# A change to a kernel

A Trainium2 kernel in Tile for eight cores. Each change is traced through the code before it is run; then its result is given, and at the end why.

## The inputs

From the reference program:

~~~python
kernel_name = 'mk_seq_postln_d2_jaxref_r8_36e66a'
~~~

The reference program's inputs, by name, type and shape, before any split over the cores:

~~~text
L0_attn_x: bfloat16 [4, 512, 512]
L0_attn_Wqkv: bfloat16 [512, 384]
L0_attn_bqkv: bfloat16 [384]
L0_attn_Wo: bfloat16 [128, 512]
L0_attn_bo: bfloat16 [512]
L0_ffn_gate_w: bfloat16 [2048, 512]
L0_ffn_gate_scale: bfloat16 [2048, 1]
L0_ffn_up_w: bfloat16 [2048, 512]
L0_ffn_up_scale: bfloat16 [2048, 1]
L0_ffn_down_w: bfloat16 [512, 2048]
L0_ffn_down_scale: bfloat16 [512, 1]
L1_attn_Wqkv: bfloat16 [512, 384]
L1_attn_bqkv: bfloat16 [384]
L1_attn_Wo: bfloat16 [128, 512]
L1_attn_bo: bfloat16 [512]
L1_ffn_w1: bfloat16 [1376, 512]
L1_ffn_w2: bfloat16 [1376, 512]
L1_ffn_w3: bfloat16 [512, 1376]
~~~

## The kernel

This version passes the check below.

~~~python
import math
import concourse.bass as bass
from concourse import mybir
from concourse.masks import make_identity
A = mybir.AluOpType
AF = mybir.ActivationFunctionType
AX = mybir.AxisListType
BF = mybir.dt.bfloat16
F32 = mybir.dt.float32
I16 = mybir.dt.int16
I32 = mybir.dt.int32
EIGHT = ("core_a", "core_b", "hbm")
NF4 = [-1.0, -0.6961928009986877, -0.5250730514526367, -0.39491748809814453, -0.28444138169288635,
       -0.18477343022823334, -0.09105003625154495, 0.0, 0.07958029955625534, 0.16093020141124725,
       0.24611230194568634, 0.33791524171829224, 0.44070982933044434, 0.5626170039176941,
       0.7229568362236023, 1.0]
BOUNDS = [(a + b) * 0.5 for a, b in zip(NF4[:-1], NF4[1:])]
NSCALE = 32766.0
def _bf(v):
    import numpy as np
    u = np.array([v], np.float32).view(np.uint32).astype(np.uint64)
    u = ((u + 0x7FFF + ((u >> 16) & 1)) >> 16) << 16
    return float(u.astype(np.uint32).view(np.float32)[0])
def _chain(codes):
    steps, acc = [], 0.0
    for c in codes:
        d = _bf(_bf(c) - acc)
        steps.append(d)
        acc = _bf(acc + d)
    return steps
def input_shard_spec():
    return {
        "L0_attn_x": (("core_a", "core_b"), None, None),
        "L0_ffn_gate_w": (EIGHT, None),
        "L0_ffn_gate_scale": (EIGHT, None),
        "L0_ffn_up_w": (EIGHT, None),
        "L0_ffn_up_scale": (EIGHT, None),
        "L0_ffn_down_w": (None, EIGHT),
        "L1_ffn_w1": (None, EIGHT),
        "L1_ffn_w2": (None, EIGHT),
        "L1_ffn_w3": (EIGHT, None),
    }
def kernel(tc, ins, outs):
    nc = tc.nc
    E = mybir.EngineType
    with tc.sbuf_pool(name="cst", bufs=1) as cp, tc.sbuf_pool(name="wk", bufs=2) as wk, tc.sbuf_pool(name="hp", bufs=1) as hp, \
            tc.psum_pool(name="ps", bufs=2) as ps, \
            tc.manual_schedule(engines={E.PE, E.Activation, E.DVE, E.Pool, E.SP}):
        _body(tc, nc, ins, outs, cp, wk, hp, ps)
def _body(tc, nc, ins, outs, cp, wk, hp, ps):
    V, S, P, T = nc.vector, nc.scalar, nc.gpsimd, nc.tensor
    pair0 = (V.partition_id() // 2) * 2
    out = outs[0][:, :, :].rearrange("b s d -> (b s) d")
    G = [list(range(8))]
    SC = 1.0 / math.sqrt(128.0)
    def ct(shape, dt, name):
        return cp.tile(shape, dt, name=name)
    def bank(tag, dt=F32):
        return ps.tile([128, 512] if dt == F32 else [128, 1024], dt, name=tag, tag=tag)
    xa = ct([128, 4, 512], BF, "xa")
    x_d = ins["L0_attn_x"][0, :, :].rearrange("(h p j) c -> p h (j c)", h=2, p=128, j=2)
    xv = xa[:].rearrange("p (h j) c -> p h (j c)", h=2)
    gw = ct([128, 2, 512], BF, "gw")
    uw = ct([128, 2, 512], BF, "uw")
    dw = ct([128, 4, 256], BF, "dw")
    wqkv = [ct([128, 4, 384], BF, f"wqkv{l}") for l in range(2)]
    wo = [ct([128, 512], BF, f"wo{l}") for l in range(2)]
    bqkv = [ct([128, 3], BF, f"bqkv{l}") for l in range(2)]
    bob = [ct([128, 512], BF, f"bob{l}") for l in range(2)]
    gsc = ct([128, 3, 4], BF, "gsc")
    nf = ct([128, 33, 64], BF, "nf")
    part = ct([128, 4], F32, "part")
    pall = ct([128, 8, 4], F32, "pall")
    wz = ct([128, 128], BF, "wz")
    V.memset(wz[:], 0.0)
    def warm(n, tag="o"):
        pt = bank(tag)
        for _ in range(n):
            T.matmul(pt[:], lhsT=wz[:], rhs=wz[:].unsqueeze(1).to_broadcast([128, 4, 128]), start=True, stop=True)
    zero = ct([128, 1], F32, "zero")
    junk = ct([128, 1], BF, "junk")
    guT = [ct([128, 2, 4, 128], BF, f"guT{j}") for j in range(2)]
    guA = [ct([128, 8, 2, 4, 128], BF, f"guA{j}") for j in range(2)]
    dT = ct([128, 2, 512], BF, "dT")
    dA = ct([128, 8, 2, 512], BF, "dA")
    w12A = ct([128, 8, 1376], BF, "w12A")
    w3A = ct([128, 8, 11, 64], BF, "w3A")
    kv = ct([128, 512], BF, "kv")
    kvA = ct([128, 8, 512], BF, "kvA")
    yo = [ct([128, 512], BF, f"yo{i}") for i in range(2)]
    g0 = guA[0][:].rearrange("p r m c h -> p (r m c h)")
    yA = [g0[:, 4096 * i:4096 * (i + 1)].rearrange("p (r d) -> p r d", r=8) for i in range(2)]
    shared = [pall, guA[0], guA[1], dA, w12A, w3A, kvA]
    with tc.collective(replica_groups=G, shared_outs=[t[:] for t in shared], sems=10) as cc:
        P.memset(nf[:, 10:11, :], 0.0)
        P.memset(nf[:, 21:22, :], 0.0)
        P.memset(nf[:, 32:33, :], 0.0)
        P.memset(gsc[:, 0:2, 2:4], 0.0)
        w3T = ct([128, 11, 64], BF, "w3T")
        P.memset(w3T[96:128, 10, :], 0.0)
        mhalf = ct([128, 1], F32, "mhalf")
        P.memset(mhalf[:], -0.5)
        ident = ct([128, 128], BF, "ident")
        make_identity(nc, ident[:])
        ones = ct([128, 128], F32, "ones")
        P.memset(ones[:], 1.0)
        V.memset(zero[:], 0.0)
        bqf = [ct([128, 3], F32, f"bqf{l}") for l in range(2)]
        sp = ct([128, 3, 4], F32, "sp")
        sn = ct([128, 3, 4], F32, "sn")
        def load_wqkv(l):
            nc.sync.dma_start(out=wqkv[l][:], in_=ins[f"L{l}_attn_Wqkv"][:, :].rearrange("(k p) f -> p k f", p=128))
        def load_wo(l):
            nc.sync.dma_start(out=wo[l][:], in_=ins[f"L{l}_attn_Wo"][:, :])
            nc.sync.dma_start(out=bob[l][:], in_=ins[f"L{l}_attn_bo"][:].unsqueeze(0).to_broadcast([128, 512]))
        def load_b(l, eng):
            with nc.allow_non_contiguous_dma(reason="small bias"):
                eng.dma_start(out=bqkv[l][:], in_=ins[f"L{l}_attn_bqkv"][:].rearrange("(k p) -> p k", p=128))
        nc.sync.dma_start(out=gw[:], in_=ins["L0_ffn_gate_w"][:, :].rearrange("(j p) d -> p j d", p=128))
        nc.sync.dma_start(out=uw[:], in_=ins["L0_ffn_up_w"][:, :].rearrange("(j p) d -> p j d", p=128))
        nc.sync.dma_start(out=dw[:], in_=ins["L0_ffn_down_w"][:, :].rearrange("(b p) h -> p b h", p=128))
        half = nc.sync.partition_id() % 2
        nc.sync.dma_start(out=xv[:, 0:1, :], in_=x_d[:, bass.ds(half, 1), :])
        nc.sync.dma_start(out=xv[:, 1:2, :], in_=x_d[:, bass.ds(1 - half, 1), :])
        load_wqkv(0)
        with nc.allow_non_contiguous_dma(reason="small scales"):
            S.dma_start(out=gsc[:, 0, 0:2], in_=ins["L0_ffn_gate_scale"][:, :].rearrange("(j p) o -> p (j o)", p=128))
            S.dma_start(out=gsc[:, 1, 0:2], in_=ins["L0_ffn_up_scale"][:, :].rearrange("(j p) o -> p (j o)", p=128))
            S.dma_start(out=gsc[:, 2, 0:4], in_=ins["L0_ffn_down_scale"][:, :].rearrange("(j p) o -> p (j o)", p=128))
        load_b(0, S)
        load_wo(0)
        for w, key in ((0, "L1_ffn_w1"), (1, "L1_ffn_w2")):
            src = ins[key][:, :]
            nc.sync.dma_start(out=nf[:, 11 * w:11 * w + 10, :], in_=src[0:1280, :].rearrange("(p t) d -> p t d", t=10))
            nc.sync.dma_start(out=nf[0:96, 11 * w + 10, :], in_=src[1280:1376, :])
        w3f = ins["L1_ffn_w3"][:, :].rearrange("(pr two) h -> pr (two h)", two=2)
        for g in range(4):
            n = min(704, 2752 - 704 * g)
            nc.sync.dma_start(out=nf[32 * g:32 * g + 32, 22:33, :].rearrange("p a b -> p (a b)")[:, 0:n],
                              in_=w3f[:, 704 * g:704 * g + n])
        load_b(1, nc.sync)
        load_wqkv(1)
        load_wo(1)
        def evac_bias(dst, src, bias, eng):
            if eng == "s":
                S.activation(out=dst, in_=src, func=AF.Identity, bias=bias)
            else:
                V.tensor_scalar(out=dst, in0=src, scalar1=bias, scalar2=None, op0=A.add)
        def copy(dst, src, eng):
            if eng == "s":
                S.activation(out=dst, in_=src, func=AF.Copy)
            else:
                V.tensor_copy(dst, src)
        sems = list(cc.sems)
        def bcast(dst, src, rep, sizes=None):
            s = sems.pop(0)
            inc = cc.remote_dma_broadcast_einops(dst, src, remote_sem=s, repeat=rep, sizes=sizes)
            cc.wait_inc(s, inc, acquire=[dst])
        am = ct([128, 33], F32, "am")
        rv = ct([128, 33], F32, "rv")
        actq, finals = [], []
        def fillA(n):
            for _ in range(n):
                if actq:
                    actq.pop(0)()
        def absmax(c):
            s = slice(11 * c, 11 * c + 11)
            V.tensor_reduce(out=am[:, s], in_=nf[:, s, :], axis=AX.X, op=A.max, apply_absolute_value=True)
            V.tensor_scalar(out=rv[:, s], in0=am[:, s], scalar1=1e-30, scalar2=1.0 / NSCALE, op0=A.max, op1=A.mult)
            V.reciprocal(rv[:, s], rv[:, s])
        nis, done = {}, [0, 0, 0]
        def scale_in(c):
            nis[c] = wk.tile([128, 704], I16, name="ni")
            def one(t):
                S.activation(out=nis[c][:, t * 64:(t + 1) * 64], in_=nf[:, 11 * c + t, :], func=AF.Copy, scale=rv[:, 11 * c + t:11 * c + t + 1])
                done[c] += 1
            actq.extend([lambda t=t: one(t) for t in range(11)])
        def nf4(c, dst):
            while done[c] < 11:
                fillA(1)
            ni = nis[c]
            neg = list(zip(range(6, -1, -1), _chain(NF4[6::-1])))
            pos = list(zip(range(7, 15), _chain(NF4[8:])))
            nacc = pacc = None
            for k in range(8):
                if k == 3 and finals:
                    finals.pop()()
                if k < 7:
                    i, d = neg[k]
                    t = wk.tile([128, 704], BF, name="nt", bufs=5)
                    V.tensor_scalar(out=t[:], in0=ni[:], scalar1=BOUNDS[i] * NSCALE, scalar2=d, op0=A.is_le, op1=A.mult)
                    if nacc is None:
                        nacc = t
                    else:
                        a2 = wk.tile([128, 704], BF, name="na")
                        (V if k < 2 else P).tensor_tensor(out=a2[:], in0=nacc[:], in1=t[:], op=A.add)
                        nacc = a2
                    yield 255 if k != 1 else 690
                i, d = pos[k]
                t = wk.tile([128, 704], BF, name="pa") if pacc is None else wk.tile([128, 704], BF, name="pt", bufs=1)
                V.tensor_scalar(out=t[:], in0=ni[:], scalar1=BOUNDS[i] * NSCALE, scalar2=d, op0=A.is_gt, op1=A.mult)
                if pacc is None:
                    pacc = t
                else:
                    a2 = wk.tile([128, 704], BF, name="pa")
                    V.tensor_tensor(out=a2[:], in0=pacc[:], in1=t[:], op=A.add)
                    pacc = a2
                yield 690
            sm = wk.tile([128, 704], BF, name="nsum")
            P.tensor_tensor(out=sm[:], in0=pacc[:], in1=nacc[:], op=A.add)
            def one(t):
                S.activation(out=dst(t), in_=sm[:, t * 64:(t + 1) * 64], func=AF.Copy, scale=am[:, 11 * c + t:11 * c + t + 1])
            finals.append(lambda: actq.extend([lambda t=t: one(t) for t in range(11)]))
        wq = [ct([128, 11, 64], BF, f"wq{c}") for c in range(3)]
        w3q = wq[2]
        wT = {}
        def finish12(c, t0, n):
            if t0 == 0:
                wT[c] = wk.tile([64, 1376], BF, name="wT")
            pt = bank("tp", BF)
            cols = 0
            for t in range(t0, t0 + n):
                r = 128 if t < 10 else 96
                T.transpose(pt[0:64, cols:cols + r], wq[c][0:r, t, :], ident[0:r, 0:r])
                cols += r
            S.activation(out=wT[c][:, t0 * 128:t0 * 128 + cols], in_=pt[0:64, 0:cols], func=AF.Copy)
        def send12(c):
            finish12(c, 0, 8)
            finish12(c, 8, 3)
            bcast(w12A[:, 4 * c:4 * c + 4, :], wT[c][:], "R (i q) f -> S (R q) i f", {"i": 4, "q": 16})
        def scatter3():
            wT[2] = w3o = wk.tile([64, 1376], BF, name="wT")
            w3qf = w3q[:].rearrange("p a b -> p (a b)")
            for g, f0, n, odd, h0 in ((0, 0, 704, 0, 0), (1, 0, 672, 0, 704), (1, 672, 32, 1, 0), (2, 0, 704, 1, 32), (3, 0, 640, 1, 736)):
                nc.sync.dma_start(out=w3o[odd:64:2, h0:h0 + n], in_=w3qf[32 * g:32 * g + 32, f0:f0 + n])
        def finish3():
            pt = bank("tp", BF)
            w3o = wT[2]
            w3p = w3o[:, 0:1280].rearrange("o (p t) -> o t p", t=10)
            for t in range(11):
                if t < 10:
                    T.transpose(pt[:, t * 64:(t + 1) * 64], w3p[:, t, :], ident[0:64, 0:64])
                else:
                    T.transpose(pt[0:96, t * 64:(t + 1) * 64], w3o[:, 1280:1376], ident[0:64, 0:64])
            S.activation(out=w3T[:, 0:10, :].rearrange("p a b -> p (a b)"), in_=pt[:, 0:640], func=AF.Copy)
            S.activation(out=w3T[0:96, 10, :], in_=pt[0:96, 640:704], func=AF.Copy)
            bcast(w3A[:].rearrange("p r t o -> p r (t o)"), w3T[:].rearrange("p t o -> p (t o)"), "R p f -> S p R f")
        def nf4_all():
            for c in range(3):
                yield from nf4(c, lambda t, c=c: wq[c][:, t, :])
                if c == 0:
                    scale_in(2)
        gen = nf4_all()
        def fill(budget):
            while budget > 0:
                c = next(gen, None)
                if c is None:
                    return
                budget -= c
        def flat(t):
            return t.rearrange("p a b -> p (a b)")
        scr = hp.tile([128, 1024], BF, name="da")
        S.activation(out=scr[:], in_=flat(gw[:]), func=AF.Abs, accum_out=part[:, 0:1])
        V.tensor_reduce(out=part[:, 1:2], in_=flat(uw[:]), axis=AX.X, op=A.add, apply_absolute_value=True)
        scr2 = hp.tile([128, 1024], BF, name="db")
        S.activation(out=scr2[:, 0:512], in_=flat(dw[:, 0:2, :]), func=AF.Abs, accum_out=part[:, 2:3])
        V.tensor_reduce(out=part[:, 3:4], in_=flat(dw[:, 2:4, :]), axis=AX.X, op=A.add, apply_absolute_value=True)
        bcast(pall[:], part[:], "R p k -> S p R k")
        V.tensor_copy(sp[:], gsc[:])
        V.tensor_scalar(out=sn[:], in0=gsc[:], scalar1=-1.0, scalar2=None, op0=A.mult)
        V.tensor_copy(bqf[0][:], bqkv[0][:])
        xT = ct([128, 4, 512], BF, "xT")
        warm(10)
        pts = [bank("tp", BF) for _ in range(2)]
        for h in range(2):
            for c in range(4):
                for k in range(2 * h, 2 * h + 2):
                    T.transpose(pts[c // 2][:, (c % 2) * 512 + k * 128: (c % 2) * 512 + (k + 1) * 128], xa[:, k, c * 128:(c + 1) * 128], ident[:])
            if h == 0:
                warm(3)
        for c in range(4):
            copy(xT[:, c, :], pts[c // 2][:, (c % 2) * 512:(c % 2 + 1) * 512], "vs"[c % 2])
        KT = ct([128, 512], BF, "KT0")
        QT = [ct([128, 256], BF, f"QT{l}") for l in range(2)]
        V0 = ct([128, 4, 128], BF, "V0")
        qp = bank("u")
        for c in range(4):
            T.matmul(qp[:, 0:256], lhsT=wqkv[0][:, c, 0:128], rhs=xT[:, c, 0:256], start=c == 0, stop=c == 3)
        red = ct([128, 4], F32, "red")
        V.tensor_reduce(out=red[:], in_=pall[:].rearrange("p r k -> p k r"), axis=AX.X, op=A.add)
        V.tensor_tensor(out=red[:, 2:3], in0=red[:, 2:3], in1=red[:, 3:4], op=A.add)
        tp = bank("o")
        T.matmul(tp[:, 0:3], lhsT=ones[:], rhs=red[:, 0:3], start=True, stop=True)
        kp = bank("g")
        for c in range(4):
            T.matmul(kp[:], lhsT=wqkv[0][:, c, 128:256], rhs=xT[:, c, :], start=c == 0, stop=c == 3)
        thr = ct([128, 2, 3], F32, "thr")
        k7 = 0.7 / (2048.0 * 512.0)
        V.tensor_scalar(out=thr[:, 0, :], in0=tp[:, 0:3], scalar1=k7, scalar2=None, op0=A.mult)
        V.tensor_scalar(out=thr[:, 1, :], in0=tp[:, 0:3], scalar1=-k7, scalar2=None, op0=A.mult)
        def ternary(dst_p, dst_n, src, m, col):
            V.tensor_scalar(out=dst_p, in0=src, scalar1=thr[:, 0, m:m + 1], scalar2=sp[:, m, col:col + 1], op0=A.is_gt, op1=A.mult)
            V.tensor_scalar(out=dst_n, in0=src, scalar1=thr[:, 1, m:m + 1], scalar2=sn[:, m, col:col + 1], op0=A.is_lt, op1=A.mult)
        tern = {}
        def gu_tern(j, m):
            a = wk.tile([128, 512], BF, name="ta")
            b = wk.tile([128, 512], BF, name="tb")
            ternary(a[:], b[:], (gw, uw)[m][:, j, :], m, j)
            tern[j, m] = a, b
        def gu_trans(j, m):
            a, b = tern[j, m]
            pt = bank("tp")
            for c in range(4):
                T.matmul(pt[:, c * 128:(c + 1) * 128], lhsT=a[:, c * 128:(c + 1) * 128], rhs=ident[:], start=True, stop=False)
                T.matmul(pt[:, c * 128:(c + 1) * 128], lhsT=b[:, c * 128:(c + 1) * 128], rhs=ident[:], start=False, stop=True)
            S.activation(out=guT[j][:, m, :, :].rearrange("p a b -> p (a b)"), in_=pt[:], func=AF.Copy)
        def gu_send(j):
            bcast(guA[j][:].rearrange("p r m c h -> p r (m c h)"), guT[j][:].rearrange("p m c h -> p (m c h)"),
                  "R p f -> S p R f")
        da = hp.tile([128, 4, 256], BF, name="da")
        db = hp.tile([128, 4, 256], BF, name="db")
        def d_tern(b4):
            ternary(da[:, b4, :], db[:, b4, :], dw[:, b4, :], 2, b4)
        def d_trans():
            for j in range(2):
                pt = bank("tp")
                for b4 in range(4):
                    T.matmul(pt[:, b4 * 128:(b4 + 1) * 128], lhsT=da[:, b4, j * 128:(j + 1) * 128], rhs=ident[:], start=True, stop=False)
                    T.matmul(pt[:, b4 * 128:(b4 + 1) * 128], lhsT=db[:, b4, j * 128:(j + 1) * 128], rhs=ident[:], start=False, stop=True)
                S.activation(out=dT[:, j, :], in_=pt[:], func=AF.Copy)
            bcast(dA[:].rearrange("p r j o -> p r (j o)"), dT[:].rearrange("p j o -> p (j o)"), "R p f -> S p R f")
        def bias_row(l):
            bp = bank("o")
            T.matmul(bp[:], lhsT=bqkv[l][:, 2:3].to_broadcast([128, 128]), rhs=wo[l][:], start=True, stop=True)
            b = ct([128, 512], F32, f"bo{l}")
            V.tensor_tensor(out=b[:], in0=bp[:], in1=bob[l][:], op=A.add)
            return b
        def scores(l, i, keys):
            sc = bank("o")
            T.matmul(sc[:], lhsT=QT[l][:, i * 128:(i + 1) * 128], rhs=keys, start=True, stop=True)
            nm = wk.tile([128, 1], F32, name=f"nm{i}")
            mx = wk.tile([128, 1], F32, name=f"mx{i}")
            V.tensor_reduce(out=mx[:], in_=sc[:], axis=AX.X, op=A.max)
            V.tensor_scalar(out=nm[:], in0=mx[:], scalar1=-SC, scalar2=None, op0=A.mult)
            pr = hp.tile([128, 512], BF, name=f"pr{i}")
            sm = wk.tile([128, 1], F32, name=f"sm{i}")
            S.activation(out=pr[:], in_=sc[:], func=AF.Exp, bias=nm[:], scale=SC, accum_out=sm[:])
            return pr, sm
        def probsT(pr, i, eng):
            pt = bank("tp", BF)
            for k in range(4):
                T.transpose(pt[:, k * 128:(k + 1) * 128], pr[:, k * 128:(k + 1) * 128], ident[:])
            pT = hp.tile([128, 4, 128], BF, name=f"pT{i}")
            copy(pT[:].rearrange("p a b -> p (a b)"), pt[:, 0:512], eng)
            return pT
        def pv_wo(l, i, pT, vals, eng):
            op = bank("u")
            for k in range(4):
                T.matmul(op[:, 0:128], lhsT=vals(k), rhs=pT[:, k, :], start=k == 0, stop=k == 3)
            oT = wk.tile([128, 128], BF, name=f"oT{i}")
            copy(oT[:], op[:, 0:128], eng)
            wp = bank("g")
            T.matmul(wp[:], lhsT=oT[:], rhs=wo[l][:], start=True, stop=True)
            return wp
        def residual(wp, sm, xb, i):
            ri = wk.tile([128, 1], F32, name=f"ri{i}")
            V.reciprocal(ri[:], sm[:])
            y = hp.tile([128, 512], F32, name=f"y{i}")
            V.scalar_tensor_tensor(out=y[:], in0=wp[:], scalar=ri[:], in1=xb[:, i, :], op0=A.mult, op1=A.add)
            return y
        def layernorm(y, dst, i, view=lambda a: a, mid=lambda: None):
            st = wk.tile([128, 6], F32, name=f"st{i}")
            V.bn_stats(out=st[:], in_=y[:])
            mv = wk.tile([128, 2], F32, name=f"mv{i}")
            V.bn_aggr(out=mv[:], in_=st[:])
            ve = wk.tile([128, 1], F32, name=f"ve{i}")
            V.tensor_scalar(out=ve[:], in0=mv[:, 1:2], scalar1=1e-5, scalar2=None, op0=A.add)
            rs = wk.tile([128, 1], F32, name=f"rs{i}")
            P.tensor_tensor(out=rs[:], in0=ve[:], in1=mhalf[:], op=A.pow)
            mid()
            V.tensor_scalar(out=dst, in0=view(y[:]), scalar1=mv[:, 0:1], scalar2=rs[:], op0=A.subtract, op1=A.mult)
        def transposed(src, dst, i, eng):
            pt = bank("tp", BF)
            for c in range(4):
                T.transpose(pt[:, c * 128:(c + 1) * 128], src[:, c * 128:(c + 1) * 128], ident[:])
            copy(dst[:, :, i * 128:(i + 1) * 128], pt[:, 0:512].rearrange("p (a b) -> p a b", a=4), eng)
        def gate_up(tiles, gl, ul, xTt, hid, n0=0, nt=256, budget=0, na=0):
            gp, up = bank("g"), bank("u")
            rows = tiles[0][1]
            for dstp, wl in ((gp, gl), (up, ul)):
                for n, (t, _) in enumerate(tiles):
                    for c in range(4):
                        T.matmul(dstp[0:rows, n * nt:(n + 1) * nt], lhsT=wl(t, c, rows), rhs=xTt[:, c, n0:n0 + nt],
                                 start=c == 0, stop=c == 3)
            N = len(tiles) * nt
            sg = wk.tile([128, 512], BF, name="sg")
            S.activation(out=sg[0:rows, 0:N], in_=gp[0:rows, 0:N], func=AF.Silu)
            t = tiles[0][0]
            V.tensor_tensor(out=hid[0:rows, t:t + len(tiles), n0:n0 + nt], in0=up[0:rows, 0:N].rearrange("p (a b) -> p a b", b=nt),
                            in1=sg[0:rows, 0:N].rearrange("p (a b) -> p a b", b=nt), op=A.mult)
            fill(budget)
            fillA(na)
        evac_bias(KT[:], kp[:], bqf[0][:, 1:2], "s")
        for m in range(2):
            gu_tern(0, m)
        evac_bias(QT[0][:], qp[:, 0:256], bqf[0][:, 0:1], "v")
        for m in range(2):
            gu_trans(0, m)
        gu_send(0)
        absmax(0)
        scale_in(0)
        fillA(4)
        pr0, sm0 = scores(0, 0, KT[:])
        pr1, sm1 = scores(0, 1, KT[:])
        absmax(1)
        vp = bank("g")
        for k in range(4):
            for c in range(4):
                T.matmul(vp[:, k * 128:(k + 1) * 128], lhsT=xT[:, c, k * 128:(k + 1) * 128],
                         rhs=wqkv[0][:, c, 256:384], start=c == 0, stop=c == 3)
        bo0 = bias_row(0)
        xb = hp.tile([128, 2, 512], F32, name="xb", tag="xb")
        for i in range(2):
            P.tensor_tensor(out=xb[:, i, :], in0=xa[:, i, :], in1=bo0[:], op=A.add)
        warm(2)
        pT0 = probsT(pr0, 0, "v")
        S.activation(out=V0[:].rearrange("p a b -> p (a b)"), in_=vp[:], func=AF.Copy)
        pT1 = probsT(pr1, 1, "s")
        warm(3)
        gu_tern(1, 0)
        wp0 = pv_wo(0, 0, pT0, lambda k: V0[:, k, :], "v")
        wp1 = pv_wo(0, 1, pT1, lambda k: V0[:, k, :], "s")
        fillA(4)
        S.activation(out=junk[:], in_=zero[:], func=AF.Silu)
        x1 = ct([128, 2, 512], BF, "x1")
        x1T = hp.tile([128, 4, 256], BF, name="x1T", tag="xTt")
        y0 = residual(wp0, sm0, xb, 0)
        layernorm(y0, x1[:, 0, :], 0, mid=lambda: gu_tern(1, 1))
        gu_trans(1, 0)
        gu_trans(1, 1)
        gu_send(1)
        warm(5)
        transposed(x1[:, 0, :], x1T, 0, "s")
        fillA(3)
        y1 = residual(wp1, sm1, xb, 1)
        layernorm(y1, x1[:, 1, :], 1, mid=lambda: (d_tern(0), d_tern(1)))
        d_tern(2)
        d_tern(3)
        scale_in(1)
        absmax(2)
        hid = hp.tile([128, 16, 256], BF, name="hid", tag="hid")
        def gu0(j, i):
            for t in (8 * j, 8 * j + 4):
                gate_up([(t + k, 128) for k in range(4)], lambda t, c, r: guA[t // 8][:, t % 8, 0, c, :],
                        lambda t, c, r: guA[t // 8][:, t % 8, 1, c, :], x1T, hid, n0=i * 128, nt=128, budget=1450, na=5)
        gu0(0, 0)
        transposed(x1[:, 1, :], x1T, 1, "s")
        gu0(0, 1)
        d_trans()
        gu0(1, 0)
        gu0(1, 1)
        V.tensor_copy(bqf[1][:], bqkv[1][:])
        x2 = ct([128, 2, 512], BF, "x2")
        x2T = hp.tile([128, 4, 256], BF, name="x2T", tag="xTt")
        kvb = {}
        def down0(i):
            dp = bank("o")
            for t in range(16):
                T.matmul(dp[:], lhsT=hid[:, t, i * 128:(i + 1) * 128], rhs=dA[:, t % 8, t // 8, :], start=t == 0, stop=t == 15)
            return dp
        def ln2(dp, i):
            y = hp.tile([128, 512], F32, name=f"y{i}")
            V.tensor_tensor(out=y[:], in0=dp[:], in1=x1[:, i, :], op=A.add)
            layernorm(y, x2[:, i, :], i, mid=lambda: fill(500))
        def kv_proj(i):
            s = slice(i * 128, (i + 1) * 128)
            kp = bank("g")
            for c in range(4):
                T.matmul(kp[:, 0:128], lhsT=wqkv[1][:, c, 128:256], rhs=x2T[:, c, s], start=c == 0, stop=c == 3)
            evac_bias(kv[:, s], kp[:, 0:128], bqf[1][:, 1:2], "s")
            vp = bank("u")
            for c in range(4):
                T.matmul(vp[:, 0:128], lhsT=x2T[:, c, s], rhs=wqkv[1][:, c, 256:384], start=c == 0, stop=c == 3)
            copy(kv[:, 256 + i * 128:384 + i * 128], vp[:, 0:128], "v")
        def q_proj(i):
            s = slice(i * 128, (i + 1) * 128)
            qp = bank("g")
            for c in range(4):
                T.matmul(qp[:, 0:128], lhsT=wqkv[1][:, c, 0:128], rhs=x2T[:, c, s], start=c == 0, stop=c == 3)
            evac_bias(QT[1][:, s], qp[:, 0:128], bqf[1][:, 0:1], "s")
        S.activation(out=junk[:], in_=zero[:], func=AF.Exp)
        dp0 = down0(0)
        fill(2500)
        fillA(22)
        ln2(dp0, 0)
        bo1 = bias_row(1)
        send12(0)
        dp1 = down0(1)
        transposed(x2[:, 0, :], x2T, 0, "s")
        kv_proj(0)
        q_proj(0)
        xb1 = hp.tile([128, 2, 512], F32, name="xb1", tag="xb")
        P.tensor_tensor(out=xb1[:, 0, :], in0=x2[:, 0, :], in1=bo1[:], op=A.add)
        fill(1000)
        ln2(dp1, 1)
        transposed(x2[:, 1, :], x2T, 1, "s")
        kv_proj(1)
        bcast(kvA[:], kv[:], "R p f -> S p R f")
        q_proj(1)
        P.tensor_tensor(out=xb1[:, 1, :], in0=x2[:, 1, :], in1=bo1[:], op=A.add)
        fill(2000)
        fillA(22)
        send12(1)
        warm(3, "g")
        kvp = ct([128, 2, 512], BF, "kvp")
        V.tensor_copy(kvp[:], kvA[:, bass.ds(pair0, 2), :])
        keys = kvp[:, :, 0:256]
        vals = lambda k: kvp[:, k // 2, 256 + (k % 2) * 128:384 + (k % 2) * 128]
        pr0, sm0 = scores(1, 0, keys)
        pr1, sm1 = scores(1, 1, keys)
        warm(3, "g")
        pT0 = probsT(pr0, 0, "v")
        warm(1, "g")
        pT1 = probsT(pr1, 1, "s")
        fill(300)
        wp0 = pv_wo(1, 0, pT0, vals, "v")
        wp1 = pv_wo(1, 1, pT1, vals, "s")
        warm(6)
        x3 = ct([128, 2, 4, 8, 16], BF, "x3")
        x3T = hp.tile([128, 4, 256], BF, name="x3T", tag="xTt")
        p3 = lambda a: a.rearrange("p (R j q) -> p R j q", R=8, j=4)
        hid1 = hp.tile([128, 11, 256], BF, name="hid1", tag="hid")
        S.activation(out=junk[:], in_=zero[:], func=AF.Silu)
        y0 = residual(wp0, sm0, xb1, 0)
        layernorm(y0, x3[:, 0].rearrange("p j R q -> p R j q"), 0, p3, mid=lambda: fill(500))
        transposed(x3[:, 0].rearrange("p j R q -> p (j R q)"), x3T, 0, "s")
        y1 = residual(wp1, sm1, xb1, 1)
        layernorm(y1, x3[:, 1].rearrange("p j R q -> p R j q"), 1, p3, mid=lambda: fill(500))
        fill(100000)
        finals.pop()()
        def gu1(i):
            for tl in ([(t, 128) for t in range(0, 4)], [(t, 128) for t in range(4, 8)], [(8, 128), (9, 128)], [(10, 96)]):
                gate_up(tl, lambda t, c, r: w12A[:, c, t * 128:t * 128 + r], lambda t, c, r: w12A[:, 4 + c, t * 128:t * 128 + r],
                        x3T, hid1, n0=i * 128, nt=128, budget=600 if i == 0 else 0, na=6)
        outv = out.rearrange("(r p j) d -> p r j d", r=8, p=128, j=2)
        def down1(i):
            dp = bank("o")
            for t in range(11):
                r = 128 if t < 10 else 96
                T.matmul(dp[:], lhsT=hid1[0:r, t, i * 128:(i + 1) * 128], rhs=w3A[0:r, :, t, :], start=t == 0, stop=t == 10)
            y = hp.tile([128, 512], F32, name=f"y{i}")
            V.tensor_tensor(out=p3(y[:]), in0=p3(dp[:]), in1=x3[:, i].rearrange("p j R q -> p R j q"), op=A.add)
            layernorm(y, yo[i][:], i)
            bcast(yA[i], yo[i][:], "R p f -> S p R f")
            nc.sync.dma_start(out=outv[:, :, i, :], in_=yA[i])
        gu1(0)
        transposed(x3[:, 1].rearrange("p j R q -> p (j R q)"), x3T, 1, "s")
        fillA(100)
        scatter3()
        gu1(1)
        finish3()
        down1(0)
        down1(1)
~~~

## The check

Each version is built for the chip and then run in the instruction-level simulator with its race detector on. The run must end, and the outputs must be finite and agree with the reference within bounds. A version can fail by a data race, a semaphore race, a deadlock, NaN or inf, wrong values, a read of memory that it has not written, or a refusal by the build. The simulator fills memory that was never written with NaN and refuses most reads of bytes that still belong to an earlier tile. Tile gives a tile its slot at its first write; tiles of one tag take their slots in the order in which the code first writes them, while other ready work may be reordered; a deadlock over slots is found when the kernel is built.

## Change 1, to the kernel above

~~~diff
--- before.py
+++ after.py
@@ -193,9 +193,9 @@
                         nacc = t
                     else:
                         a2 = wk.tile([128, 704], BF, name="na")
-                        (V if k < 2 else P).tensor_tensor(out=a2[:], in0=nacc[:], in1=t[:], op=A.add)
+                        (V if k < 4 else P).tensor_tensor(out=a2[:], in0=nacc[:], in1=t[:], op=A.add)
                         nacc = a2
-                    yield 255 if k != 1 else 690
+                    yield 690 if 0 < k < 4 else 255
                 i, d = pos[k]
                 t = wk.tile([128, 704], BF, name="pa") if pacc is None else wk.tile([128, 704], BF, name="pt", bufs=1)
                 V.tensor_scalar(out=t[:], in0=ni[:], scalar1=BOUNDS[i] * NSCALE, scalar2=d, op0=A.is_gt, op1=A.mult)
@@ -452,12 +452,13 @@
         def gu0(j, i):
             for t in (8 * j, 8 * j + 4):
                 gate_up([(t + k, 128) for k in range(4)], lambda t, c, r: guA[t // 8][:, t % 8, 0, c, :],
-                        lambda t, c, r: guA[t // 8][:, t % 8, 1, c, :], x1T, hid, n0=i * 128, nt=128, budget=1450, na=5)
+                        lambda t, c, r: guA[t // 8][:, t % 8, 1, c, :], x1T, hid, n0=i * 128, nt=128, budget=1400, na=5)
         gu0(0, 0)
         transposed(x1[:, 1, :], x1T, 1, "s")
         gu0(0, 1)
         d_trans()
         gu0(1, 0)
+        bo1 = bias_row(1)
         gu0(1, 1)
         V.tensor_copy(bqf[1][:], bqkv[1][:])
         x2 = ct([128, 2, 512], BF, "x2")
@@ -490,10 +491,9 @@
             evac_bias(QT[1][:, s], qp[:, 0:128], bqf[1][:, 0:1], "s")
         S.activation(out=junk[:], in_=zero[:], func=AF.Exp)
         dp0 = down0(0)
-        fill(2500)
+        fill(2000)
         fillA(22)
         ln2(dp0, 0)
-        bo1 = bias_row(1)
         send12(0)
         dp1 = down0(1)
         transposed(x2[:, 0, :], x2T, 0, "s")
@@ -501,17 +501,15 @@
         q_proj(0)
         xb1 = hp.tile([128, 2, 512], F32, name="xb1", tag="xb")
         P.tensor_tensor(out=xb1[:, 0, :], in0=x2[:, 0, :], in1=bo1[:], op=A.add)
-        fill(1000)
         ln2(dp1, 1)
         transposed(x2[:, 1, :], x2T, 1, "s")
         kv_proj(1)
         bcast(kvA[:], kv[:], "R p f -> S p R f")
         q_proj(1)
         P.tensor_tensor(out=xb1[:, 1, :], in0=x2[:, 1, :], in1=bo1[:], op=A.add)
-        fill(2000)
+        fill(2500)
         fillA(22)
         send12(1)
-        warm(3, "g")
         kvp = ct([128, 2, 512], BF, "kvp")
         V.tensor_copy(kvp[:], kvA[:, bass.ds(pair0, 2), :])
         keys = kvp[:, :, 0:256]
@@ -557,7 +555,7 @@
         transposed(x3[:, 1].rearrange("p j R q -> p (j R q)"), x3T, 1, "s")
         fillA(100)
         scatter3()
+        finish3()
         gu1(1)
-        finish3()
         down1(0)
         down1(1)
~~~

### Trace

1. The diff, in order.
   - nf4: the `nacc` add moves from Pool to Vector for k=2,3; negative-side yields become 690 for k=1..3, 255 otherwise. Tags "na", "nt".
   - gu0: `budget=1450` becomes 1400.
   - `bo1 = bias_row(1)` moves ahead of `gu0(1, 1)`; tag "o", `wo[1]`, `bqkv[1]`, `bob[1]`.
   - `fill(2500)` before `ln2(dp0, 0)` becomes 2000.
   - `fill(1000)` is removed; `fill(2000)` before `send12(1)` becomes 2500; `warm(3, "g")` there is removed.
   - `finish3()` moves ahead of `gu1(1)`; tags "tp", "wT", buffers `w3T`, `w3A`.

2. Add on Vector. Operands `nacc` and `t` are BF tiles in SBUF, [128, 704], output bf16 in SBUF. That is legal for Vector, and all start at partition 0, so the two-input quadrant hazard in the Trainium skill's VectorE page does not arise. "nt" has 5 slots and "na" 2; each "na" is last read by the next add or by `sm`. Closed.

3. The yields steer how far each `fill` runs `gen`, so the trips are counted. New yields per c: k0 255,690; k1, k2, k3 690,690 each; k4, k5, k6 255,690 each; k7 690. That is 15 yields.
   The eight gu0 fills of 1400:
   - fill 1: 255, 690, 690 → -235 (through k1 negative).
   - fill 2: 690, 690, 690 → -670 (through k2 positive).
   - fill 3: 690, 690, 255 → -235 (through k4 negative).
   - fill 4: 690, 255, 690 → -235 (through k5).
   - fill 5: 255, 690, 690 → -235 (c=0 at its last yield, 15).
   - fill 6: emits `sm` for c=0, appends its final, calls `scale_in(2)`, enters c=1: 255, 690, 690.
   - fill 7: k1 positive, k2 both, → -670.
   - fill 8: enters k=3, so `if k == 3 and finals: finals.pop()()` queues the c=0 writes; 690, 690, 255 → -235.
   24 yields in all.

4. Is `wq[0]` complete before `send12(0)`? `fillA` with na=5 drains `scale_in(1)` by gate 3. `scale_in(2)` adds 11 at gate 6; gates 6 to 8 run 15 entries, so 4 of the 11 c=0 writes are done. `fill(2000)` takes 690, 255, 690, 255, 690 → -580, reaching c=1 k6 positive (29 yields). `fillA(22)` runs the other 7 writes. `send12(0)` reads written data. Closed.

5. Is `wq[1]` complete before `send12(1)`? `ln2(dp0, 0)` has `mid=lambda: fill(500)`: one yield, c=1 k7 (30). The old `fill(1000)` is gone. `ln2(dp1, 1)`, fill(500): emits `sm` for c=1, appends its final, enters c=2, with `done[2]` already 11; 255 → 245, 690 → -445 (32, through k0). `fill(2500)`: 690 → 1810, 690 → 1120, 690 → 430, 690 → -260 (36, through c=2 k2 positive). The loop stops there. The k=3 test that pops the c=1 final sits after that yield and is not executed.

6. Does anything else queue those writes? The only other pop is `finals.pop()()` after `fill(100000)`, much later. So `fillA(22)` finds no c=1 write in `actq`. `send12(1)` then calls `finish12(1, 0, 8)`, issuing `T.transpose(..., wq[c][0:r, t, :], ...)` on `wq[1]`. That tile comes from `ct`, with its own name, and its only writer is the ScalarE `one(t)` with `dst(t)`. The first such write is emitted after the later `fill(300)` enters k=3. The read precedes every write in trace order.
   Control on the old counts: gu0 fills end in c=1 at k5 positive; `fill(2500)` reaches c=2 k0; fill(500) gives k1 negative, fill(1000) reaches k2 positive, and the second ln2 fill(500) enters k=3. There the pop came before `fillA(22)`, which agrees with the passing run.

7. bias_row early: `bo1` takes an "o" bank, read by Vector at once, before `down0(0)` takes its own. `load_b(1)` and `load_wo(1)` were issued at the start. Closed.

8. Removing `warm(3, "g")` drops only matmuls into a bank nobody reads. No wait leaves with it.

9. finish3 early: `fillA(100)` and `scatter3()` still precede it, so `wT[2]` is written before the transposes; two "tp" slots are recycled by ScalarE copies. `down1` still reads `w3A` after `bcast`. Closed.

10. Forecast: the one fault is certain on every schedule, since the writes do not exist in the trace before the transposes. The transposes in `send12(1)` should be met as a read of never-written `wq[1]`; NaN in the outputs would only be its consequence.

Verdict before the run: it reads memory that it has not written, or goes out of bounds (chance of passing: 3 in 100).

### Result

The version produced NaN or inf.

~~~text
concourse.bass_interp.WorkerFailure: Worker process crashed during simulation: 1 (exit code 1), 3 (exit code 1), 4 (exit code 1), 5 (exit code 1), 6 (exit code 1), 7 (exit code 1), 8 (exit code 1)
Worker 1 raised bass_rust.NonfiniteError: tp_1115 has 65536 nan elements, 100%
(The other workers' errors are in this exception's `raised`, and on stderr.)
~~~

## Trying a fix

Steps 5 and 6 found this fault. `tp_1115` is a "tp" bank whose 65536 nan elements fit `pt[0:64, ...]` times the 1024 columns of `finish12(1, 0, 8)`. A repair must reach the c=2, k=3 pop before `fillA(22)`; the preceding `fill(2500)` is the nearest lever.

~~~diff
--- before.py
+++ after.py
@@ -508,5 +508,5 @@
         q_proj(1)
         P.tensor_tensor(out=xb1[:, 1, :], in0=x2[:, 1, :], in1=bo1[:], op=A.add)
-        fill(2500)
+        fill(3000)
         fillA(22)
         send12(1)
~~~

The four yields of 690 now leave 240, so `next(gen, None)` enters k=3, queues the eleven c=1 writes and yields 690, ending at -450. `fillA(22)` then emits all of them before `send12(1)`. The later fills start one or two yields further on, and `fill(100000)` still finishes c=2 and leaves one final to pop. The remaining risk is a second fault hidden behind the NaN, in the early `finish3()` for example; steps 7 to 9 weigh against it. Chance of passing: 93 in 100.

The patched version passed the check.

The pass bears out that `fill(3000)` cures the fault: `wq[1]` is written before `send12(1)`; it was not run on a chip. It gives up a little of the new spacing, with one more negative-side step ahead of the send. The order still hangs on a budget, which nothing guards. A repair need not reach the k=3 pop: by the code the c=1 final is already in `finals` after the second `ln2`, so a `finals.pop()()` just before `fillA(22)`, with `fill(2500)` kept, would queue the same writes (not run). Another place is `send12(1)` after `fill(300)`, with a `fillA(22)` between (not run). The early `finish3()` passes in this version but was not tested alone.

## Why change 1 failed

The deciding rule comes from the code: a read traced ahead of the only writes of its tile has nothing to wait for. Before the change the second `ln2` had already entered c=2, k=3, so `fillA(22)` found the writes queued.

On a chip the unpatched run would be harmed too: by the code the transposes precede every write, so stale SBUF bytes would be broadcast as the second weight (not run).

The trace in hindsight. The forecast named the right fault. Step 5 decided it: the recount gives 24, 29, 30, 32 and 36 yields. Step 6's control also recounts: the old budgets gave 27, 32, 33, 36 and 38. Step 10 said the fault "should be met as a read of never-written `wq[1]`" with NaN "in the outputs" a consequence; the message was a NonfiniteError on the transposes' own result, not on an output. The early `finish3()` and `bias_row(1)` also stand in the patched version, which passed with only the one budget changed.

To carry over. When yield costs or `fill` budgets of a generator that issues work are changed, recount its position at each consumer, and check that the step which queues the consumer's writes has been passed, not only the step that computes their source, and that the queue has then been drained far enough to emit them.
